# A change to a kernel

A Trainium2 kernel in Tile for eight cores. Each change is traced through the code before it is run; then its result is given, and at the end why.

## The inputs

From the reference program:

~~~python
kernel_name = 'mk_macaron_d1_jaxref_r8_c119d0'
~~~

The reference program's inputs, by name, type and shape, before any split over the cores:

~~~text
L0_attn_hidden_states: bfloat16 [4, 512, 256]
L0_attn_wq_a: bfloat16 [256, 64]
L0_attn_q_a_norm_w: bfloat16 [64]
L0_attn_wq_b: bfloat16 [64, 2048]
L0_attn_wkv_a: bfloat16 [256, 128]
L0_attn_kv_a_norm_w: bfloat16 [64]
L0_attn_wkv_b: bfloat16 [64, 2048]
L0_attn_wo: bfloat16 [1024, 256]
L0_ffn_gate_kernel: bfloat16 [256, 8]
L0_ffn_w0_kernel: bfloat16 [8, 256, 512]
L0_ffn_w1_kernel: bfloat16 [8, 256, 512]
L0_ffn_wo_kernel: bfloat16 [8, 512, 256]
~~~

## The kernel

This version passes the check below. Parts that the changes do not touch are left out, as marked.

~~~python
import contextlib
import functools
import math
import ml_dtypes
import numpy as np
import concourse.bass as bass
from concourse import mybir
from concourse.libnrt import (
    PhysicalAddress,
    get_dma_mask_from_physical,
    logical_to_physical_core_id,
)
P = 128
BF = mybir.dt.bfloat16
F32 = mybir.dt.float32
I32 = mybir.dt.int32
ACT = mybir.ActivationFunctionType
ALU = mybir.AluOpType
NE, EMB, MLP, NH, T = 8, 256, 512, 16, 256
NP = NH // 2
SCALE = 128 ** -0.5
KVW = 512 + 130
CAP = 64
CAP1 = 56
ALL = [list(range(8))]
EXPSET = "natural_log_exp_and_others"
def input_shard_spec():
    return {"L0_attn_hidden_states": (("core_a", "core_b"), "hbm", None)}
def _rope_tables():
    dim, seq, base, factor, orig = 64, 512, 10000.0, 40.0, 512
    def mscale(scale, m):
        return 1.0 if scale <= 1 else 0.1 * m * math.log(scale) + 1.0
# ... lines 33 to 35 left out
    def corr(n):
        return dim * math.log(orig / (n * 2 * math.pi)) / (2 * math.log(base))
# ... lines 38 to 49 left out
def _phys(logical, node):
    return logical_to_physical_core_id(logical, node, trn_type="TRN2")
def kernel(tc, ins, outs):
    nc = tc.nc
    V, S, G, PE, SP = nc.vector, nc.scalar, nc.gpsimd, nc.tensor, nc.sync
    ET = mybir.EngineType
# ... lines 56 to 81 left out
    ):
        peer = ap_.tile([P, KVW], BF, name="peer")
        gat = ap_.tile([P, 8, 2, EMB], BF, name="gat")
        dwarm = wp.tile([P, 512], BF, name="dwarm")
# ... lines 86 to 91 left out
        x_sb = ap_.tile([P, 2, EMB], BF, name="x_sb")
        cst = wp.tile([P, 320], BF, name="cst")
        idb, tri, iota = cst[:, 0:128], cst[:, 128:256], cst[:, 256:320]
        SP.dma_start(out=x_sb[:, 0, :], in_=x_in[0, 0:P])
        wg16 = wp.tile([P, 2, NE], BF, name="wg16")
        S.dma_start(out=x_sb[:, 1, :], in_=x_in[0, P:T])
        S.dma_start(out=cst[:], in_=cst_d[:, :])
        wgf = wp.tile([P, 2, 2, NE], F32, name="wgf")
        ones = wp.tile([P, P], BF, name="ones")
        idf = wp.tile([P, P], F32, name="idf")
        G.memset(ones[:], 1.0)
        w0 = [wp.tile([P, 2, MLP], BF, name=f"w0_{e}") for e in range(NE)]
        w1 = [wp.tile([P, 2, MLP], BF, name=f"w1_{e}") for e in range(NE)]
        wo = [wp.tile([P, 4, EMB], BF, name=f"wo_{e}") for e in range(NE)]
        def load_expert(e, out_proj=True):
            SP.dma_start(out=w0[e][:], in_=ins["L0_ffn_w0_kernel"][e].rearrange("(k p) m -> p k m", p=P))
            SP.dma_start(out=w1[e][:], in_=ins["L0_ffn_w1_kernel"][e].rearrange("(k p) m -> p k m", p=P))
            if out_proj:
                load_out(e)
        def load_out(e):
            SP.dma_start(out=wo[e][:], in_=ins["L0_ffn_wo_kernel"][e].rearrange("(k p) m -> p k m", p=P))
        wqn = wp.tile([64, NH, 64], BF, name="wqn")
        WA = wp.tile([P, 4, 4, 64], BF, name="WA")
        wkn = wp.tile([64, NH, 64], BF, name="wkn")
        wvn = wp.tile([64, NH, 64], BF, name="wvn")
        wao = wp.tile([P, NP, EMB], BF, name="wao")
        wa = wp.tile([P, 2, 192], BF, name="wa")
        wac = wp.tile([P, 2, 256], BF, name="wac")
        nw = wp.tile([P, 2], BF, name="nw")
        ktab = wp.tile([P, 2, 2, 64], F32, name="ktab")
        qtab = wp.tile([P, 3, T], F32, name="qtab")
# ... lines 123 to 147 left out
        mhalf = wp.tile([P, 2], F32, name="mhalf")
        eps5 = wp.tile([P, 1], F32, name="eps5")
        nmu = wp.tile([P, 2], F32, name="nmu")
        dum = wp.tile([P, 8], F32, name="dum")
        kc = wp.tile([P, 2], BF, name="kc")
# ... lines 153 to 156 left out
        def table(func, dep):
            S.activation(out=dum[0:1, 0:1], in_=dep, func=func)
        def rsqrt_pool(dst, var, eps):
            ve = wk.tile(list(var.shape), F32, name="ve")
            V.tensor_scalar(out=ve[:], in0=var, scalar1=eps, scalar2=None, op0=ALU.add)
            G.tensor_tensor(out=dst, in0=ve[:], in1=mhalf[:, 0:var.shape[1]], op=ALU.pow)
        def rsqrt_act(dst, var, eps):
            ln = wk.tile(list(var.shape), F32, name="lnv")
            S.activation(out=ln[:], in_=var, func=ACT.Ln, bias=eps[:])
            S.activation(out=dst, in_=ln[:], func=ACT.Exp, scale=-0.5)
        def warm(n, cols=512):
            t = ps.tile([P, 512], F32, name="h")
            for _ in range(n):
                PE.matmul(out=t[:, 0:cols], lhsT=dwarm[:, 0:128], rhs=dwarm[:, 0:cols], start=True, stop=True)
        def ln_stats(src):
            st = wk.tile([P, 6], F32, name="bnst")
            mv = wk.tile([P, 2], F32, name="mv")
            V.bn_stats(out=st[:], in_=src)
            V.bn_aggr(out=mv[:], in_=st[:])
            return mv
        fsl = ap_.tile([P, 2, T], BF, name="fsl")
        fit = ap_.tile([P, 4, T], BF, name="fit")
        fs = ap_.tile([P, 32], F32, name="fs")
        class Ffn:
            def __init__(self, src, tag, final):
                self.src, self.tag, self.final = src, tag, final
                self.acc = [src[:, t, :] for t in range(2)]
                def pair(shape, dt, name):
                    return [ap_.tile(shape, dt, name=f"{name}{tag}{t}") for t in range(2)]
                self.xTT = ap_.tile([P, 2, 2, P], BF, name="xT" + tag)
# ... lines 187 to 191 left out
                self.ohwT = pair([P, 4, P], BF, "ohwT")
                self.its, self.h1, self.ys, self.mv = {}, {}, {}, {}
                self.gt, self.xg, self.yp, self.th = {}, {}, {}, {}
                self.sx = None
                self.cap = CAP1 if tag == "a" else CAP
                self.itp = [ap_.tile([P, 4, P], BF, name=f"it{tag}{e}") if e else None for e in range(4 if tag == "a" else NE)]
                if tag == "a":
                    self.itp[0] = ap_.tile([P, 4, P], BF, name="ita0")
                    for it in self.itp:
                        G.memset(it[:].rearrange("p m (a c) -> p m a c", a=2)[:, :, :, CAP1:CAP], 0.0)
                self.yp[0] = [wk.tile([P, EMB], BF, name=f"yp{t}") for t in range(2)]
                for t in range(2):
                    G.memset(self.yp[0][t][64 * t:64 * t + 64], 0.0)
            def stats(self, t):
                mv = ln_stats(self.src[:, t, :])
                rstd = wk.tile([P, 2], F32, name="rstd")
                rsqrt_pool(rstd[:, 0:1], mv[:, 1:2], 1e-5)
                self.mv[t] = mv, rstd
            def rhalf(self, t):
                rstd = self.mv[t][1]
                G.tensor_scalar(out=rstd[:, 1:2], in0=rstd[:, 0:1], scalar1=-0.5, scalar2=None, op0=ALU.mult)
            def norm(self, t):
                mv, rstd = self.mv[t]
                V.tensor_scalar(out=self.xh[t][:], in0=self.src[:, t, :], scalar1=mv[:, 0:1], scalar2=rstd[:, 0:1],
                                op0=ALU.subtract, op1=ALU.mult)
            def flip(self, t, cp=None, big=False):
                pT = ps.tile([P, 2, P], BF, name="h") if big else pm.tile([P, 2, P], BF, name="m")
                for k in range(2):
                    PE.transpose(out=pT[:, k, :], in_=self.xh[t][:, k * P:(k + 1) * P], identity=idb)
                (cp or V.tensor_copy)(out=self.xT[t], in_=pT[:])
            def gate_t(self, t, cp):
                pT = pm.tile([P, 2, P], self.src.dtype, name="m")
                for k in range(2):
                    PE.transpose(out=pT[:, k, :], in_=self.src[:, t, k * P:(k + 1) * P], identity=idb if self.src.dtype == BF else idf[:])
                cp(out=self.gT[t][:], in_=pT[:])
            def gate_mm(self, t):
                lgp = self.gt[t] = pm.tile([P, NE], F32, name="m")
                for k in range(2):
                    PE.matmul(out=lgp[:], lhsT=self.gT[t][:, k, :], rhs=wgf[:, t, k, :], start=(k == 0), stop=(k == 1))
            def gate_a(self, t):
                m8 = wk.tile([P, 8], F32, name="m8")
                V.max(out=m8[:], in_=self.gt[t][:])
                self.gt[t] = self.gt[t], m8
            def gate_b(self, t, th=True):
                lg, m8 = self.gt[t]
                V.tensor_scalar(out=self.mkb[t][:], in0=lg[:], scalar1=m8[:, 1:2], scalar2=0.25, op0=ALU.is_ge, op1=ALU.mult)
                self.lgm = getattr(self, "lgm", {})
                lgs = wk.tile([P, NE], F32, name="lgs")
                V.tensor_copy(out=lgs[:], in_=lg[:])
                self.lgm[t] = lgs, m8
                if th:
                    self.gate_th(t)
            def gate_th(self, t):
                lg, m8 = self.lgm[t]
                rstd = self.mv[t][1]
                nb = wk.tile([P, 1], F32, name="nb")
                V.tensor_scalar(out=nb[:], in0=m8[:, 0:1], scalar1=m8[:, 1:2], scalar2=rstd[:, 1:2], op0=ALU.add, op1=ALU.mult)
                self.th[t] = wk.tile([P, NE], F32, name="th")
                S.activation(out=self.th[t][:], in_=lg[:], func=ACT.Tanh, bias=nb[:], scale=rstd[:, 0:1])
            def gate_p(self, t):
                pos = pm.tile([P, NE], F32, name="m")
                PE.matmul(out=pos[:], lhsT=tri, rhs=self.mkb[t][:], start=True, stop=True)
                self.gt[t] = pos
            def gate_c(self, t):
                pos = self.gt[t]
                pm_ = wk.tile([P, NE], BF, name="posm")
                V.scalar_tensor_tensor(out=pm_[:], in0=self.mkb[t][:], scalar=-128.0, in1=pos[:], op0=ALU.mult, op1=ALU.add)
                self.gt[t] = pm_
            def gate_w(self, t):
                V.scalar_tensor_tensor(out=self.cw[t][:], in0=self.th[t][:], scalar=1.0, in1=self.mkb[t][:], op0=ALU.add, op1=ALU.mult)
            def gate_d(self, t):
                V.tensor_tensor(out=self.oh[t][:], in0=iota.unsqueeze(1).to_broadcast([P, NE, CAP]),
                                in1=self.gt[t][:].unsqueeze(2).to_broadcast([P, NE, CAP]), op=ALU.is_equal)
            def gate_e(self, t):
                G.tensor_tensor(out=self.ohw[t][:], in0=self.oh[t][:],
                                in1=self.cw[t][:].unsqueeze(2).to_broadcast([P, NE, CAP]), op=ALU.mult)
            def flip_oh(self, t):
                pT = pm.tile([P, 4, P], BF, name="m")
                for p in range(4):
                    PE.transpose(out=pT[:, p, :], in_=self.ohw[t][:, 2 * p:2 * p + 2, :].rearrange("p a b -> p (a b)"), identity=idb)
                V.tensor_copy(out=self.ohwT[t][:], in_=pT[:])
            def _hid(self, key, e, rhs, mid=None):
                for w, wt in enumerate((w0[e], w1[e])):
                    hp = ps.tile([P, 4, P], F32, name="h")
# ... lines 276 to 278 left out
                                      start=(k == 0), stop=(k == 1))
                    if w == 0:
                        sl = self.sl = wk.tile([P, 4, P], BF, name="sl")
                        S.activation(out=sl[:], in_=hp[:], func=ACT.Silu)
                        if mid is not None:
                            mid()
                self.h1[key] = hp, sl
            def hid_part(self, hp, wt, t, ms):
                for m in ms:
                    for k in range(2):
                        PE.matmul(out=hp[:, m, :], lhsT=wt[:, k, m * P:(m + 1) * P], rhs=self.xT[t][:, k, :],
                                  start=(k == 0), stop=(k == 1))
            def hid(self, e, t, mid=None):
                self._hid((e, t), e, lambda k: self.xT[t][:, k, :], mid)
            def mul(self, *key):
                hp, sl = self.h1.pop(key)
                it = self.its[key] = wk.tile([P, 4, P], BF, name="it")
                V.tensor_tensor(out=it[:], in0=hp[:], in1=sl[:], op=ALU.mult)
            def proj(self, *key):
                it = self.its.pop(key)
                if key not in self.ys:
                    self.ys[key] = pm.tile([P, EMB], F32, name="m")
                y = self.ys[key]
                for m in range(4):
                    PE.matmul(out=y[:], lhsT=it[:, m, :], rhs=wo[key[0]][:, m, :], start=(m == 0), stop=(m == 3))
            def add(self, e, t):
                y = self.ys.pop((e, t))
                dst = wk.tile([P, EMB], F32, name="accs")
                col = e ^ t
                V.scalar_tensor_tensor(out=dst[:], in0=y[:], scalar=self.cw[t][:, col:col + 1], in1=self.acc[t],
                                       op0=ALU.mult, op1=ALU.add)
                self.acc[t] = dst[:]
            def gather(self, p):
                xg = pm.tile([P, 2, 2, P], F32, name="m")
                first = 1 if p == 0 else 0
                for t in range(2):
                    for k in range(2):
                        for i in range(first, 2):
                            off = (i ^ t) * CAP
                            PE.matmul(out=xg[:, i, k, off:off + CAP1], lhsT=self.xh[t][:, k * P:(k + 1) * P],
                                      rhs=self.oh[t][:, 2 * p + (i ^ t), 0:CAP1], start=True, stop=True)
                x = self.xg[p] = wk.tile([P, 2, 2, P], BF, name="xgs")
                v = [a[:].rearrange("p i k (h c) -> p (i k) h c", c=CAP)[:, 2 * first:4, :, 0:CAP1] for a in (x, xg)]
                S.copy(out=v[0], in_=v[1])
            def shid(self, e):
                p, i = e // 2, e % 2
                def cut(a):
                    return a.rearrange("p (h c) -> p h c", c=CAP)[:, :, 0:CAP1]
                for w, wt in enumerate((w0[e], w1[e])):
                    hp = ps.tile([P, 4, P], F32, name="h")
                    for m in range(4):
                        for k in range(2):
                            PE.matmul(out=cut(hp[:, m, :]), lhsT=wt[:, k, m * P:(m + 1) * P], rhs=cut(self.xg[p][:, i, k, :]),
                                      start=(k == 0), stop=(k == 1))
                    if w == 0:
                        sl = wk.tile([P, 4, P], BF, name="sl")
                        S.activation(out=self.cut4(sl), in_=self.cut4(hp), func=ACT.Silu)
                self.h1[e,] = hp, sl
            def cut4(self, a):
                return a[:].rearrange("p m (h c) -> p (m h) c", c=CAP)[:, :, 0:CAP1]
            def smul(self, e):
                hp, sl = self.h1.pop((e,))
                it = self.its[e,] = self.itp[e % 4]
                V.tensor_tensor(out=self.cut4(it), in0=self.cut4(hp), in1=self.cut4(sl), op=ALU.mult)
            def gatherh(self, p, t):
                xg = pm.tile([P, 2, 2, CAP], F32, name="m")
                first = 1 if p == 0 else 0
                for k in range(2):
                    for i in range(first, 2):
                        PE.matmul(out=xg[:, i, k, :], lhsT=self.xh[t][:, k * P:(k + 1) * P],
                                  rhs=self.oh[t][:, 2 * p + (i ^ t), :], start=True, stop=True)
                x = self.xg[p, t] = wk.tile([P, 2, 2, CAP], BF, name="xgh")
                S.copy(out=x[:, first:2], in_=xg[:, first:2])
            def flowh(self, e, t):
                p, i = e // 2, e % 2
                hp = ps.tile([P, 2, 4, CAP], F32, name="h")
                for w, wt in enumerate((w0[e], w1[e])):
                    for m in range(4):
                        for k in range(2):
                            PE.matmul(out=hp[:, w, m, :], lhsT=wt[:, k, m * P:(m + 1) * P], rhs=self.xg[p, t][:, i, k, :],
                                      start=(k == 0), stop=(k == 1))
                sl = wk.tile([P, 4, CAP], BF, name="slh")
                S.activation(out=sl[:], in_=hp[:, 0], func=ACT.Silu)
                self.h1[e, t, "h"] = hp, sl
            def mulh(self, e, t):
                hp, sl = self.h1.pop((e, t, "h"))
                if (e,) not in self.its:
                    self.its[e,] = self.itp[e]
                off = (e % 2 ^ t) * CAP
                V.tensor_tensor(out=self.its[e,][:, :, off:off + CAP], in0=hp[:, 1], in1=sl[:], op=ALU.mult)
            def yout(self, e, cps=None):
                p, i = e // 2, e % 2
                y = self.ys.pop((e,))
                if i == 0:
                    self.yp[p] = [wk.tile([P, EMB], BF, name=f"yp{t}") for t in range(2)]
                yp = self.yp[p]
                cp = S.copy if self.tag == "b" else V.tensor_copy
                c0, c1 = cps or (cp, cp)
                c0(out=yp[1 - i][64:128], in_=y[64:128])
                c1(out=yp[i][0:64], in_=y[0:64])
            def scatter(self, p, ts=(0, 1)):
                if p == 0:
                    self.sx = pm.tile([P, 2, EMB], F32, name="m")
                for t in ts:
                    PE.matmul(out=self.sx[:, t, :], lhsT=self.ohwT[t][:, p, :], rhs=self.yp[p][t][:],
                              start=(p == 0 and t == 0), stop=(p == 3), skip_group_check=True)
            def finish(self, t):
                V.tensor_tensor(out=self.final[:, t, :], in0=self.sx[:, t, :], in1=self.acc[t], op=ALU.add)
            def flag(self, bad=None):
                fl = pm.tile([1, 48], F32, name="m")
                n = 14
                for lo, t, c0, c1 in ((0, 0, 1, 8), (7, 1, 2, 8), (13, 1, 0, 1)):
                    PE.matmul(out=fl[:, lo:lo + c1 - c0], lhsT=kc[:, 0:1], rhs=self.mkb[t][:, c0:c1], start=True, stop=True)
                if bad is not None:
                    n = 46
                    PE.matmul(out=fl[:, 14:46], lhsT=kc[:, 1:2], rhs=bad, start=True, stop=True)
                fi = ap_.tile([1, 1], I32, name="flag" + self.tag)
                V.tensor_reduce(out=fi[:], in_=fl[:, 0:n], axis=mybir.AxisListType.X, op=ALU.max)
                return fi
            def dense(self, experts, clear, hp=None):
                hp = hp or [[ps.tile([P, 2, T], F32, name="h") for _ in range(2)] for _ in range(2)]
                for e in experts:
                    for w, wt in enumerate((w0[e], w1[e])):
                        for m in range(4):
                            for k in range(2):
                                PE.matmul(out=hp[m // 2][w][:, m % 2, :].rearrange("p (t c) -> p t c", t=2),
                                          lhsT=wt[:, k, m * P:(m + 1) * P], rhs=self.xTT[:, :, k, :], start=(k == 0), stop=(k == 1))
                    for j in range(2):
                        S.activation(out=fsl[:], in_=hp[j][0][:], func=ACT.Silu)
                        V.tensor_tensor(out=fit[:, 2 * j:2 * j + 2, :], in0=hp[j][1][:], in1=fsl[:], op=ALU.mult)
                    for t in range(2):
                        y = hp[t][0][:, 0, :]
                        for m in range(4):
                            PE.matmul(out=y, lhsT=fit[:, m, t * P:(t + 1) * P], rhs=wo[e][:, m, :], start=(m == 0), stop=(m == 3))
                        col = e ^ t
                        V.scalar_tensor_tensor(out=self.acc[t], in0=y, scalar=self.cw[t][:, col:col + 1], in1=self.acc[t],
                                               op0=ALU.mult, op1=ALU.add)
                if clear:
                    V.memset(self.sx[:], 0.0)
                    for t in range(2):
                        V.memset(self.ohwT[t][:], 0.0)
            def regate(self, t, tp, lgt):
                lg, gp = lgt[:, 0, 0:NE], lgt[:, 1, :].rearrange("p (k c) -> p k c", k=2)
                V.bn_stats(out=fs[:, 0:6], in_=self.src[:, t, :])
                V.bn_aggr(out=fs[:, 6:8], in_=fs[:, 0:6])
                S.activation(out=fs[:, 9:10], in_=fs[:, 7:8], func=ACT.Ln, bias=eps5[:])
                S.activation(out=fs[:, 8:9], in_=fs[:, 9:10], func=ACT.Exp, scale=-0.5)
                V.tensor_scalar(out=self.xh[t][:], in0=self.src[:, t, :], scalar1=fs[:, 6:7], scalar2=fs[:, 8:9], op0=ALU.subtract, op1=ALU.mult)
                for k in range(2):
                    PE.transpose(out=tp[:, k, :], in_=self.xh[t][:, k * P:(k + 1) * P], identity=idb)
                    PE.transpose(out=gp[:, k, :], in_=self.src[:, t, k * P:(k + 1) * P], identity=idf[:])
                V.tensor_copy(out=self.xT[t], in_=tp[:, 0:2, :])
                V.tensor_copy(out=self.gT[t][:], in_=gp)
                for k in range(2):
                    PE.matmul(out=lg, lhsT=self.gT[t][:, k, :], rhs=wgf[:, t, k, :], start=(k == 0), stop=(k == 1))
                V.max(out=fs[:, 10:18], in_=lg)
                V.tensor_scalar(out=self.mkb[t][:], in0=lg, scalar1=fs[:, 11:12], scalar2=0.25, op0=ALU.is_ge, op1=ALU.mult)
                V.tensor_scalar(out=fs[:, 0:1], in0=fs[:, 10:11], scalar1=fs[:, 11:12], scalar2=-0.5, op0=ALU.add, op1=ALU.mult)
                V.tensor_scalar(out=fs[:, 0:1], in0=fs[:, 0:1], scalar1=fs[:, 8:9], scalar2=None, op0=ALU.mult)
                S.activation(out=fs[:, 24:32], in_=lg, func=ACT.Tanh, bias=fs[:, 0:1], scale=fs[:, 8:9])
                V.scalar_tensor_tensor(out=self.cw[t][:], in0=fs[:, 24:32], scalar=1.0, in1=self.mkb[t][:], op0=ALU.add, op1=ALU.mult)
                V.tensor_copy(out=self.acc[t], in_=self.src[:, t, :])
            def sum_sx(self, t):
                dst = wk.tile([P, EMB], F32, name="accs")
                V.tensor_tensor(out=dst[:], in0=self.sx[:, t, :], in1=self.acc[t], op=ALU.add)
                self.acc[t] = dst[:]
            def add_fin(self, e, t):
                col = e ^ t
                V.scalar_tensor_tensor(out=self.final[:, t, :], in0=self.ys.pop((e, t))[:], scalar=self.cw[t][:, col:col + 1],
                                       in1=self.acc[t], op0=ALU.mult, op1=ALU.add)
            def sparse(self, hooks):
                def flow(e):
                    self.shid(e)
                    self.smul(e)
                def down(e):
                    self.proj(e)
                    self.yout(e)
                def hook(k):
                    for fn in hooks.get(k, ()):
                        fn()
                self.gather(1)
                flow(1)
                hook(1)
                flow(2)
                hook(2)
                down(1)
                flow(3)
                hook(3)
                self.gather(2)
                self.scatter(0)
                down(2)
                flow(4)
                hook(4)
                down(3)
                flow(5)
                hook(5)
                self.gather(3)
                self.scatter(1)
                down(4)
                flow(6)
                hook(6)
                down(5)
                flow(7)
                self.scatter(2)
                hook(7)
        qsc = wp.tile([P, 1], F32, name="qsc")
        ksc = wp.tile([P, 2], F32, name="ksc")
        vsc = wp.tile([P, 1], F32, name="vsc")
        WB = wp.tile([P, 4, 2, 64], BF, name="WB")
        WkBD = wp.tile([P, NP, 128], BF, name="WkBD")
        WvBD = wp.tile([P, NP, 128], BF, name="WvBD")
        WqT = wp.tile([P, NP, 64], BF, name="WqT")
        Wvo = wp.tile([P, NP, EMB], BF, name="Wvo")
        def prep_pool():
            G.memset(eps5[:], 1e-5)
            for t in range(2):
                G.tensor_scalar(out=nmu[:, t:t + 1], in0=f1.mv[t][0][:, 0:1], scalar1=-1.0, scalar2=None, op0=ALU.mult)
            G.memset(WkBD[:], 0.0)
            G.memset(WvBD[:], 0.0)
            G.memset(ksc[:], 1.0)
        def prep_sc():
            G.tensor_scalar(out=qsc[:], in0=nw[:, 0:1], scalar1=8.0 * SCALE, scalar2=None, op0=ALU.mult)
            G.tensor_scalar(out=vsc[:], in0=nw[:, 1:2], scalar1=8.0, scalar2=None, op0=ALU.mult)
            G.tensor_scalar(out=ksc[64:128, 0:1], in0=nw[64:128, 1:2], scalar1=8.0, scalar2=None, op0=ALU.mult)
            G.tensor_scalar(out=ksc[0:64, 1:2], in0=nw[0:64, 1:2], scalar1=8.0, scalar2=None, op0=ALU.mult)
        def sum_wa():
            ws = pm.tile([P, 192], F32, name="m")
            for k in range(2):
                PE.matmul(out=ws[:], lhsT=ones[:], rhs=wa[:, k, :], start=(k == 0), stop=(k == 1))
            return ws
        def prep_wa(ws):
            V.scalar_tensor_tensor(out=wac[:, :, 0:192], in0=ws[:].unsqueeze(1).to_broadcast([P, 2, 192]), scalar=-1.0 / EMB,
                                   in1=wa[:], op0=ALU.mult, op1=ALU.add)
            raw = wac[:, :, 128:192].rearrange("p k (j o) -> p k j o", o=2)
            rot = wac[:, :, 192:256].rearrange("p k (j o) -> p k j o", o=2)
            G.tensor_scalar(out=rot[:, :, :, 0], in0=raw[:, :, :, 1], scalar1=-1.0, scalar2=None, op0=ALU.mult)
            G.tensor_copy(out=rot[:, :, :, 1], in_=raw[:, :, :, 0])
        def prep_wb(h0, h1):
            for h in range(2):
                qpe = WA[:, h0:h1, 3 * h, :].rearrange("r g (j o) -> r g j o", o=2)
                wb = WB[:, h0:h1, h, :].rearrange("r g (j o) -> r g j o", o=2)
                G.tensor_scalar(out=wb[:, :, :, 0], in0=qpe[:, :, :, 1], scalar1=-1.0, scalar2=None, op0=ALU.mult)
                G.tensor_copy(out=wb[:, :, :, 1], in_=qpe[:, :, :, 0])
        def prep_flip(src):
            tq = pm.tile([P, NP, 64], BF, name="m") if src is wqn else ps.tile([P, NP, 64], BF, name="h")
            for q in range(NP):
                PE.transpose(out=tq[:, q, :], in_=src[:, 2 * q:2 * q + 2, :].rearrange("r h d -> r (h d)"), identity=idb[0:64, 0:64])
            return tq
        def prep_bd(tq, dst, swap, cps):
            cps[0](out=dst[0:64, :, swap:swap + 64], in_=tq[0:64])
            cps[1](out=dst[64:128, :, 64 - swap:128 - swap], in_=tq[64:128])
        wsp = {}
        def prep_ws(g, evac=True):
            mp = wsp[g] = ps.tile([64, 4, 128], F32, name="h")
            for q in range(4):
                PE.matmul(out=mp[:, q, :], lhsT=WqT[:, g * 4 + q, :], rhs=WkBD[:, g * 4 + q, :], start=True, stop=True)
            if evac:
                WSc(g)
        def WSc(g):
            mp = wsp[g][:].rearrange("r (a p) n -> r a p n", p=2)
            for p in range(2):
                S.copy(out=WA[64 * p:64 * p + 64, g * 2:g * 2 + 2, 1:3, :].rearrange("r g b c -> r g (b c)"), in_=mp[:, :, p, :])
        def prep_wvo(g, act):
            vp = ps.tile([P, 2, EMB], F32, name="h")
            for q in range(2):
                PE.matmul(out=vp[:, q, :], lhsT=WvBD[:, g * 2 + q, :], rhs=wao[:, g * 2 + q, :], start=True, stop=True)
            if act:
                S.activation(out=Wvo[:, g * 2:g * 2 + 2, :], in_=vp[:], func=ACT.Copy, scale=vsc[:])
            else:
                V.tensor_scalar(out=Wvo[:, g * 2:g * 2 + 2, :], in0=vp[:], scalar1=vsc[:], scalar2=None, op0=ALU.mult)
        table(ACT.Silu, dum[0:1, 1:2])
        x1 = ap_.tile([P, 2, EMB], F32, name="x1")
        f1 = Ffn(x_sb, "a", x1)
        warm(7)
        f1.stats(0)
        f1.stats(1)
        f1.rhalf(0)
        f1.rhalf(1)
        f1.gate_t(0, S.copy)
        f1.gate_t(1, S.copy)
        wsum = pm.tile([P, NE], F32, name="m")
        for k in range(2):
# ... lines 561 to 564 left out
        for o in range(2):
            V.tensor_copy(out=wgf[:, 1].rearrange("p k (a o) -> p k a o", o=2)[:, :, :, o],
                          in_=wgf[:, 0].rearrange("p k (a o) -> p k a o", o=2)[:, :, :, 1 - o])
        warm(1)
        f1.flip(0, S.copy)
        f1.norm(1)
        f1.gate_mm(0)
        f1.flip(1, S.copy)
        f1.gate_mm(1)
        f1.gate_a(0)
        f1.hid(0, 0, mid=lambda: (f1.gate_b(0), f1.gate_p(0)))
# ... lines 576 to 584 left out
        f1.gate_w(0)
        f1.gate_w(1)
        f1.gate_e(0)
        f1.gate_e(1)
        G.tensor_copy(out=idf[:], in_=idb)
        f1.gather(0)
        f1.mul(0, 1)
        fl1 = f1.flag()
        prep_pool()
        x2T = ap_.tile([P, 2, 2, P], BF, name="x2T")
        mine = ap_.tile([P, KVW], BF, name="mine")
        cm = mine[:, 512:642].rearrange("p (t c) -> p t c", t=2)
        keyT = mine[:, 0:512].rearrange("p (h k) -> p h k", h=2)
        qcp = ap_.tile([P, 2, 2, 64], BF, name="qcp")
        kcat = ap_.tile([P, 2, 192], BF, name="kcat")
        kAB = ap_.tile([P, 2, 2, 64], F32, name="kAB")
        qlT = ap_.tile([P, 2, P], BF, name="qlT")
        ssq = ap_.tile([P, 2, 2], F32, name="ssq")
        rst = ap_.tile([P, 2, 2], F32, name="rst")
        junk = ap_.tile([P, 2, 2, 64], F32, name="junk")
        xc = ap_.tile([P, 2, EMB], BF, name="xc")
        lats, latp, st2, lnv = {}, {}, {}, {}
        G.memset(cm[:, :, 64:65], 1.0)
        ve2 = ap_.tile([P, 2], F32, name="ve2")
        rs2 = ap_.tile([P, 2], F32, name="rs2")
        epq = ap_.tile([P, 2], F32, name="epq")
        def lat_aggr(t):
            mv = wk.tile([P, 2], F32, name="mv")
            V.bn_aggr(out=mv[:], in_=st2[t][:])
            V.tensor_scalar(out=ve2[:, t:t + 1], in0=mv[:, 1:2], scalar1=1e-5, scalar2=None, op0=ALU.add)
        def lat_rs():
            G.tensor_tensor(out=rs2[:], in0=ve2[:], in1=mhalf[:], op=ALU.pow)
            V.tensor_scalar(out=epq[:], in0=ve2[:], scalar1=64e-6, scalar2=None, op0=ALU.mult)
        def lat_center(t):
            S.activation(out=xc[:, t, :], in_=x1[:, t, :], func=ACT.Identity, bias=nmu[:, t:t + 1])
        def lat_stats(t):
            st2[t] = wk.tile([P, 6], F32, name="bnst")
            V.bn_stats(out=st2[t][:], in_=x1[:, t, :])
        def lat_flip(t, cp):
            pT = pm.tile([P, 2, P], BF, name="m")
            for k in range(2):
                PE.transpose(out=pT[:, k, :], in_=xc[:, t, k * P:(k + 1) * P], identity=idb)
            cp(out=x2T[:, t], in_=pT[:])
        def lat_mm(t):
            lq = lats[t] = pm.tile([P, P], F32, name="m")
            lp = latp[t] = ps.tile([P, 2, 64], F32, name="h")
            for k in range(2):
                PE.matmul(out=lq[:], lhsT=x2T[:, t, k, :], rhs=wac[:, k, 0:128], start=(k == 0), stop=(k == 1))
            for k in range(2):
                PE.matmul(out=lp[:].rearrange("p c d -> p (c d)"), lhsT=x2T[:, t, k, :], rhs=wac[:, k, 128:256], start=(k == 0), stop=(k == 1))
        def lat_sq(t):
            for i in range(2):
                S.activation(out=junk[:, t, i], in_=lats[t][:, i * 64:i * 64 + 64], func=ACT.Square, accum_out=ssq[:, t, i:i + 1])
        def lat_ln(t):
            lnv[t] = wk.tile([P, 2], F32, name="lnv")
            S.activation(out=lnv[t][:], in_=ssq[:, t, :], func=ACT.Ln, bias=epq[:, t:t + 1])
        def lat_exp(t):
            S.activation(out=rst[:, t, :], in_=lnv[t][:], func=ACT.Exp, scale=-0.5)
        def lat_pe(t):
            V.scalar_tensor_tensor(out=kAB[:, t], in0=latp[t][:], scalar=rs2[:, t:t + 1], in1=ktab[:, t], op0=ALU.mult, op1=ALU.mult)
        def lat_pa(t):
            V.tensor_tensor(out=kcat[:, t, :].rearrange("p (a d) -> p a d", d=64)[:, 0:3:2, :],
                            in0=kAB[:, t, 0:1, :].to_broadcast([P, 2, 64]), in1=kAB[:, t, 1:2, :].to_broadcast([P, 2, 64]), op=ALU.add)
        def lat_scale_q(t):
            V.tensor_scalar(out=qcp[:, t], in0=lats[t][:, 0:64].unsqueeze(1).to_broadcast([P, 2, 64]), scalar1=rst[:, t, 0:1], scalar2=None, op0=ALU.mult)
        def lat_scale_k(t):
            V.tensor_scalar(out=kcat[:, t, 64:128], in0=lats[t][:, 64:128], scalar1=rst[:, t, 1:2], scalar2=None, op0=ALU.mult)
        def lat_cm(t):
            G.tensor_copy(out=cm[:, t, 0:64], in_=kcat[:, t, 64:128])
        def lat_k(t, act):
            kT = pm.tile([P, 2, P], BF, name="m")
            PE.transpose(out=kT[:, 0, :], in_=kcat[:, t, 0:128], identity=idb)
            PE.transpose(out=kT[:, 1, :], in_=kcat[:, t, 64:192], identity=idb)
            for h in range(2):
                dst = keyT[:, h, t * P:(t + 1) * P]
                if act:
                    S.activation(out=dst, in_=kT[:, h, :], func=ACT.Copy, scale=ksc[:, h:h + 1])
                else:
                    V.tensor_scalar(out=dst, in0=kT[:, h, :], scalar1=ksc[:, h:h + 1], scalar2=None, op0=ALU.mult)
        def lat_q(t):
            qT = pm.tile([P, P], BF, name="m")
            PE.transpose(out=qT[:], in_=qcp[:, t].rearrange("p a d -> p (a d)"), identity=idb)
            S.activation(out=qlT[:, t, :], in_=qT[:], func=ACT.Copy, scale=qsc[:])
        def guard1():
            rv1 = nc.values_load(fl1[0:1, 0:1], engines=[ET.PE, ET.Activation, ET.DVE])
            for lo, hi in ((1, 5), (5, 8)):
                with tc.If(rv1 > CAP1, preferred_fallthrough_block=False):
                    f1.dense(range(lo, hi), hi == 8)
                    S.preload_act_table_set(EXPSET)
        fl = {}
        def flips(**kw):
            for k, w in kw.items():
                fl[k] = prep_flip(w)
        hooks1 = {
            1: [lambda: f1.proj(0, 0), lambda: f1.flip_oh(0), lambda: f1.proj(0, 1)],
            2: [lambda: f1.add(0, 0), lambda: f1.flip_oh(1)],
            3: [lambda: f1.add(0, 1)],
        }
        f1.sparse(hooks1)
        S.preload_act_table_set(EXPSET)
        f1.proj(6)
        wsm = sum_wa()
        f1.proj(7)
        f1.yout(6, (S.copy, S.copy))
        prep_wa(wsm)
        f1.yout(7, (S.copy, S.copy))
        flips(q=wqn)
        f1.scatter(3)
        guard1()
        S.copy(out=WqT[:], in_=fl["q"][:])
        f1.finish(0)
        f1.finish(1)
        lat_center(0)
        lat_center(1)
        flips(k=wkn)
        lat_stats(0)
        lat_stats(1)
        qt = ap_.tile([P, 2, 2, NP, P], BF, name="qt")
        ex = {}
        ctxT = [ap_.tile([P, NP, P], BF, name=f"ctxT{t}") for t in range(2)]
        rcs = ap_.tile([P, 8, 4], F32, name="rcs")
        rcl = ap_.tile([P, 32], F32, name="rcl")
        bad = ap_.tile([P, 32], BF, name="bad")
        x2 = ap_.tile([P, 2, EMB], F32, name="x2")
        ctxn = {}
        def qprep(u, add_eng):
            t, g = u // 4, u % 4
            rb = [pm.tile([P, 3, P], F32, name="m") for _ in range(2)]
            wa4 = WA[:, g].rearrange("r b c -> r (b c)")
            for i, w in enumerate((wa4[:, 0:128], wa4[:, 128:256], WB[:, g].rearrange("r h c -> r (h c)"))):
                for p in range(2):
                    lo = 64 * p
                    PE.matmul(out=rb[p][:, i, :], lhsT=w[lo:lo + 64], rhs=qlT[lo:lo + 64, t, :], start=True, stop=True)
            ts = slice(t * P, (t + 1) * P)
            tb = wk.tile([P, 2, P], BF, name="tb")
            for p in range(2):
                V.tensor_tensor(out=tb[:, p], in0=rb[p][:, 2, :], in1=qtab[:, 2, ts], op=ALU.mult)
                V.tensor_tensor(out=qt[:, t, :, 2 * g + p, :], in0=rb[p][:, 0:2, :], in1=qtab[:, 0:2, ts], op=ALU.mult)
            gs = slice(2 * g, 2 * g + 2)
            for h in range(2):
                hs = slice(64 * h, 64 * h + 64)
                add_eng.tensor_tensor(out=qt[hs, t, h, gs, :], in0=qt[hs, t, h, gs, :], in1=tb[hs], op=ALU.add)
        def score(u, s, kv):
            t, g = u // 4, u % 4
            x = ex[u, s] = wk.tile([P, 2, 2, 2, P], BF, name=f"ex{s}")
            for kt in range(2):
                sc = ps.tile([P, 2, 2, P], F32, name="h")
                for h in range(2):
                    PE.matmul(out=sc[:, h], lhsT=kv[:, h * T + kt * P:h * T + (kt + 1) * P],
                              rhs=qt[:, t, h, 2 * g:2 * g + 2, :], start=True, stop=True)
                S.activation(out=x[:, kt], in_=sc[:], func=ACT.Exp)
        def ctx(u):
            cx = pm.tile([P, 2, 2, 65], F32, name="m")
            for p in range(2):
                for h in range(2):
                    for j in range(4):
                        kv = (mine, peer)[j // 2]
                        PE.matmul(out=cx[:, p, h, :], lhsT=ex[u, j // 2][:, j % 2, h, p, :],
                                  rhs=kv[:, 512 + (j % 2) * 65:512 + (j % 2) * 65 + 65],
                                  start=(j == 0), stop=(j == 3))
            rc = rcs[:, u, :].rearrange("p (a b c) -> p a b c", a=2, b=2)
            V.reciprocal(out=rc, in_=cx[:, :, :, 64:65])
            cn = ctxn[u] = wk.tile([P, 2, 2, 64], BF, name="ctxn")
            V.tensor_tensor(out=cn[:], in0=cx[:, :, :, 0:64], in1=rc.to_broadcast([P, 2, 2, 64]), op=ALU.mult)
        def flipc(u, cp=V.tensor_copy, big=False):
            t, g = u // 4, u % 4
            cT = ps.tile([P, 2, P], BF, name="h") if big else pm.tile([P, 2, P], BF, name="m")
            for p in range(2):
                PE.transpose(out=cT[:, p, :], in_=ctxn[u][:, p].rearrange("p h d -> p (h d)"), identity=idb)
            cp(out=ctxT[t][:, 2 * g:2 * g + 2, :], in_=cT[:])
        aos = {}
        def wvo(t, g0, g1):
            if g0 == 0:
                aos[t] = ps.tile([P, EMB], F32, name="h") if t else pm.tile([P, EMB], F32, name="m")
            for q in range(2 * g0, 2 * g1):
                PE.matmul(out=aos[t][:], lhsT=ctxT[t][:, q, :], rhs=Wvo[:, q, :], start=(q == 0), stop=(q == NP - 1))
            if g1 == 4:
                V.tensor_tensor(out=x2[:, t, :], in0=aos[t][:], in1=x1[:, t, :], op=ALU.add)
        def exact_attention(sc, tp):
            fx = fsl[:].rearrange("p a (b c) -> p (a b) c", c=P)
            fxT = fit[:, 0:2, :].rearrange("p a (b c) -> p (a b) c", c=P)
            fc = ap_.tile([P, 2, 64], BF, name="fc")
            fm = ap_.tile([P, 2], F32, name="fm")
            for t in range(2):
                for q in range(NP):
                    for h in range(2):
                        for i, kv in enumerate((mine, peer)):
                            PE.matmul(out=sc[:, i, :], lhsT=qt[:, t, h, q, :], rhs=kv[:, h * T:(h + 1) * T], start=True, stop=True)
                        V.tensor_reduce(out=fm[:, 0:1], in_=sc[:], axis=mybir.AxisListType.XY, op=ALU.max)
                        V.tensor_scalar(out=fm[:, 0:1], in0=fm[:, 0:1], scalar1=-1.0, scalar2=None, op0=ALU.mult)
                        S.activation(out=fx, in_=sc[:].rearrange("p a b -> p (a b)").rearrange("p (j k) -> p j k", k=P),
                                     func=ACT.Exp, bias=fm[:, 0:1])
                        for j in range(4):
                            PE.transpose(out=tp[:, j, :], in_=fx[:, j, :], identity=idb)
                        V.tensor_copy(out=fxT, in_=tp[:])
                        for j in range(4):
                            c0 = 512 + (j % 2) * 65
                            PE.matmul(out=sc[:, 0, 0:65], lhsT=fxT[:, j, :], rhs=(mine, peer)[j // 2][:, c0:c0 + 65],
                                      start=(j == 0), stop=(j == 3))
                        V.reciprocal(out=fm[:, 1:2], in_=sc[:, 0, 64:65])
                        V.tensor_scalar(out=fc[:, h, :], in0=sc[:, 0, 0:64], scalar1=fm[:, 1:2], scalar2=None, op0=ALU.mult)
                    PE.transpose(out=tp[:, 0, :], in_=fc[:].rearrange("p h d -> p (h d)"), identity=idb)
                    V.tensor_copy(out=ctxT[t][:, q, :], in_=tp[:, 0, :])
                for q in range(NP):
                    PE.matmul(out=sc[:, 1, :], lhsT=ctxT[t][:, q, :], rhs=Wvo[:, q, :], start=(q == 0), stop=(q == NP - 1))
                V.tensor_tensor(out=x2[:, t, :], in0=sc[:, 1, :], in1=x1[:, t, :], op=ALU.add)
        lat_flip(0, S.copy)
        lat_aggr(0)
        lat_aggr(1)
        lat_rs()
        prep_wb(0, 1)
        lat_flip(1, V.tensor_copy)
        warm(2)
        prep_bd(fl["k"], WkBD, 0, (S.copy, V.tensor_copy))
        lat_mm(0)
        lat_mm(1)
        warm(1)
        prep_ws(0, False)
        prep_sc()
# ... lines 804 to 814 left out
        flips(v=wvn)
        warm(2)
        lat_scale_q(0)
        lat_scale_k(0)
# ... lines 819 to 822 left out
        qprep(0, V)
        prep_bd(fl["v"], WvBD, 0, (S.copy, S.copy))
        lat_k(1, True)
        prep_ws(1)
# ... lines 827 to 845 left out
        f2 = Ffn(x2, "b", fin)
        for u in range(1, 8):
            if u + 1 < 8:
                score(u + 1, 0, mine)
            if u == 1:
                lat_q(1)
            if u <= 3:
                prep_wvo(u, False)
            if u == 6:
                wvo(0, 3, 4)
                f2.stats(0)
                f2.rhalf(0)
            if u < 7:
                ctx(u - 1)
            score(u, 1, peer)
            if u == 7:
                table(ACT.Silu, ex[7, 1][0:1, 1, 0, 0, 0:1])
                f2.norm(0)
                ctx(6)
            if u + 3 < 8:
                qprep(u + 3, G)
            if u == 7:
                f2.gate_mm(0)
                f2.gate_a(0)
                f2.gate_b(0, False)
                ctx(7)
                wvo(1, 0, 1)
                flipc(5, S.copy, True)
                f2.flip(0, None, True)
                flipc(6, S.copy, True)
            elif u >= 2:
                flipc(u - 2)
            if u == 5:
                wvo(0, 0, 3)
            if u == 6:
                f2.gate_t(0, V.tensor_copy)
        f2.gate_p(0)
        f2.gate_c(0)
        wvo(1, 1, 2)
        flipc(7)
        f2.gate_d(0)
        f2.hid(0, 0, mid=lambda: (wvo(1, 2, 4), f2.gatherh(0, 0), f2.gatherh(1, 0)))
        f2.stats(1)
        f2.rhalf(1)
        f2.gate_t(1, S.copy)
        f2.flowh(1, 0)
        f2.mul(0, 0)
        f2.gate_mm(1)
        f2.gate_th(0)
        f2.gate_a(1)
        f2.gate_b(1, False)
        f2.flowh(2, 0)
        f2.mulh(1, 0)
        f2.gate_w(0)
        f2.gate_e(0)
        f2.gate_p(1)
        f2.gatherh(2, 0)
        f2.gate_c(1)
        f2.norm(1)
        f2.flowh(3, 0)
        f2.mulh(2, 0)
        f2.gate_d(1)
        f2.proj(0, 0)
        f2.gatherh(3, 0)
        f2.mulh(3, 0)
        f2.flowh(4, 0)
        f2.gatherh(0, 1)
        f2.gatherh(1, 1)
        f2.flowh(5, 0)
        f2.mulh(4, 0)
        f2.flowh(1, 1)
        f2.mulh(5, 0)
        f2.flip_oh(0)
        f2.flowh(6, 0)
        f2.mulh(1, 1)
        f2.gate_th(1)
        f2.gatherh(2, 1)
        f2.flowh(2, 1)
        f2.proj(1)
        f2.yout(1)
        f2.mulh(6, 0)
        f2.gate_w(1)
        f2.gate_e(1)
        f2.flowh(7, 0)
        f2.mulh(2, 1)
        f2.flip(1)
        f2.flowh(3, 1)
        f2.mulh(7, 0)
        f2.proj(2)
        f2.mulh(3, 1)
        f2.yout(2)
        f2.add(0, 0)
        rflat = rcs[:].rearrange("p a b -> p (a b)")
        G.tensor_scalar(out=rcl[:], in0=rflat, scalar1=1e-20, scalar2=1e20, op0=ALU.max, op1=ALU.min)
        V.tensor_tensor(out=bad[:], in0=rcl[:], in1=rflat, op=ALU.not_equal)
        f2.flip_oh(1)
        f2.flowh(4, 1)
        f2.proj(3)
        f2.mulh(4, 1)
        f2.yout(3)
        f2.gatherh(3, 1)
        f2.flowh(5, 1)
        fl2 = f2.flag(bad[:])
        f2.scatter(0)
        f2.proj(4)
        f2.mulh(5, 1)
        f2.yout(4)
        f2.flowh(6, 1)
        rv2 = nc.values_load(fl2[0:1, 0:1], engines=[ET.PE, ET.Activation, ET.DVE])
        f2.scatter(1)
        f2.proj(5)
        f2.mulh(6, 1)
        f2.yout(5)
        f2.flowh(7, 1)
        f2.proj(6)
        f2.mulh(7, 1)
        f2.scatter(2)
        f2.yout(6)
        hp0 = ps.tile([P, 4, P], F32, name="h")
        f2.hid_part(hp0, w0[0], 1, range(4))
        sl01 = wk.tile([P, 4, P], BF, name="sl")
        S.activation(out=sl01[:], in_=hp0[:], func=ACT.Silu)
        f2.proj(7)
        y7 = f2.ys[7,]
        f2.yout(7)
        hps = [ps.tile([P, 4, P], F32, name="h") for _ in range(2)]
        for k in range(2):
            f2.hid_part(hps[k], w1[0], 1, range(2 * k, 2 * k + 2))
        f2.scatter(3, (0,))
        y01 = f2.ys[0, 1] = y7
        it01 = wk.tile([P, 4, P], BF, name="it")
        accs = list(f2.acc)
        V.tensor_tensor(out=it01[:, 0:2], in0=hps[0][:, 0:2], in1=sl01[:, 0:2], op=ALU.mult)
        with tc.If(rv2 <= CAP, preferred_fallthrough_block=True) as ok:
            f2.finish(0)
            V.tensor_tensor(out=it01[:, 2:4], in0=hps[1][:, 2:4], in1=sl01[:, 2:4], op=ALU.mult)
            for m in range(4):
                if m == 2:
                    f2.scatter(3, (1,))
                PE.matmul(out=y01[:], lhsT=it01[:, m, :], rhs=wo[0][:, m, :], start=(m == 0), stop=(m == 3))
        with ok.Else():
            f2.acc = accs
            hp = [[ps.tile([P, 2, T], F32, name="h"), ps.tile([P, 2, T], F32, name="h")],
                  [ps.tile([P, 2, T], F32, name="h"), pm.tile([P, 2, T], F32, name="m")]]
            sc = hp[0][0]
            tp = pm.tile([P, 4, P], BF, name="m")
            exact_attention(sc, tp)
            f2.regate(0, tp, sc)
            f2.regate(1, tp, sc)
            f2.dense(range(NE), False, hp)
            V.tensor_copy(out=fin[:, 0, :], in_=f2.acc[0])
            V.memset(f2.sx[:, 1, :], 0.0)
            V.memset(y01[:], 0.0)
        f2.sum_sx(1)
        f2.add_fin(0, 1)
        for arm in tc.SwitchCoreId([ET.Pool], n=512):
            lg_ = arm.logical
            r = lg_ % 8
            if r == 0:
                n_in = 0
                for o in range(1, 8):
                    src = _phys(lg_ + o, arm.node_id_4)
                    n_in += get_dma_mask_from_physical(src, int(arm) % 128).bit_count()
                cc.wait_inc(rv_o0, n_in, acquire=[gat[:, :, 0, :]])
                cc.wait_inc(rv_o1, n_in, acquire=[gat[:, :, 1, :]])
                continue
            dst = _phys(lg_ - r, arm.node_id_4)
            pa = PhysicalAddress.from_phys(dst, node_id=arm.node_id_4)
            mask = get_dma_mask_from_physical(int(arm) % 128, dst)
            for t, sem in ((0, rv_o0), (1, rv_o1)):
                cc.remote_dma(gat[:, r, t, :], fin[:, t, :], remote_sem=sem, pid=pa.pnc, routing_id=arm.pa.rid, dma_engine_mask=mask)
        ov = out.rearrange("b (h t p) e -> p (b h) t e", h=2, p=P)
        SP.dma_start(out=ov[:, :, 0], in_=gat[:, :, 0, :])
        S.dma_start(out=ov[:, :, 1], in_=gat[:, :, 1, :])
~~~

## The check

Each version is built for the chip and then run in the instruction-level simulator with its race detector on. The run must end, and the outputs must be finite and agree with the reference within bounds. A version can fail by a data race, a semaphore race, a deadlock, NaN or inf, wrong values, a read of memory that it has not written, or a refusal by the build. The simulator fills memory that was never written with NaN and refuses most reads of bytes that still belong to an earlier tile. Tile gives a tile its slot at its first write; tiles of one tag take their slots in the order in which the code first writes them, while other ready work may be reordered; a deadlock over slots is found when the kernel is built.

## Change 1, to the kernel above

~~~diff
--- before.py
+++ after.py
@@ -683,11 +683,12 @@
         f1.sparse(hooks1)
         S.preload_act_table_set(EXPSET)
         f1.proj(6)
+        f1.proj(7)
         wsm = sum_wa()
-        f1.proj(7)
         f1.yout(6, (S.copy, S.copy))
+        f1.yout(7, (S.copy, S.copy))
         prep_wa(wsm)
-        f1.yout(7, (S.copy, S.copy))
+        warm(4)
         flips(q=wqn)
         f1.scatter(3)
         guard1()
@@ -946,32 +947,34 @@
         f2.gatherh(3, 1)
         f2.flowh(5, 1)
         fl2 = f2.flag(bad[:])
-        f2.scatter(0)
+        f2.scatter(0, (0,))
         f2.proj(4)
         f2.mulh(5, 1)
         f2.yout(4)
         f2.flowh(6, 1)
         rv2 = nc.values_load(fl2[0:1, 0:1], engines=[ET.PE, ET.Activation, ET.DVE])
-        f2.scatter(1)
+        f2.scatter(1, (0,))
         f2.proj(5)
         f2.mulh(6, 1)
         f2.yout(5)
         f2.flowh(7, 1)
         f2.proj(6)
         f2.mulh(7, 1)
-        f2.scatter(2)
+        f2.scatter(2, (0,))
         f2.yout(6)
+        f2.proj(7)
+        y7 = f2.ys[7,]
+        f2.yout(7)
         hp0 = ps.tile([P, 4, P], F32, name="h")
         f2.hid_part(hp0, w0[0], 1, range(4))
         sl01 = wk.tile([P, 4, P], BF, name="sl")
         S.activation(out=sl01[:], in_=hp0[:], func=ACT.Silu)
-        f2.proj(7)
-        y7 = f2.ys[7,]
-        f2.yout(7)
         hps = [ps.tile([P, 4, P], F32, name="h") for _ in range(2)]
-        for k in range(2):
-            f2.hid_part(hps[k], w1[0], 1, range(2 * k, 2 * k + 2))
+        f2.hid_part(hps[0], w1[0], 1, range(2))
         f2.scatter(3, (0,))
+        for p in range(3):
+            f2.scatter(p, (1,))
+        f2.hid_part(hps[1], w1[0], 1, range(2, 4))
         y01 = f2.ys[0, 1] = y7
         it01 = wk.tile([P, 4, P], BF, name="it")
         accs = list(f2.acc)
~~~

### Trace

1. The hunks in order.
   - Hunk 1 (end of `f1.sparse`): `f1.proj(7)` moves above `sum_wa()`, so tag "m" in `pm` is first written y6, y7, ws instead of y6, ws, y7. `f1.yout(7, ...)` moves above `prep_wa(wsm)`. `warm(4)` adds one "h" tile and four matmuls.
   - Hunk 2a: `f2.scatter(0)`, `(1)`, `(2)` become `(p, (0,))`. They touch `f2.sx`, `ohwT[0]` and `yp[p][0]`.
   - Hunk 2b: `proj(7)`, `y7` and `yout(7)` move above `hp0`.
   - Hunk 2c: `hid_part(hps[0], ...)`, then `scatter(3,(0,))`, then `for p in range(3): f2.scatter(p, (1,))`, then `hid_part(hps[1], ...)`.

2. Hunk 1, tag "m". Could y7 need a slot that only ws frees, or the reverse? y6 is read by `f1.yout(6, (S.copy, S.copy))`, y7 by `f1.yout(7, ...)`, and ws by `prep_wa(wsm)`. None of these readers waits for a later "m" tile. The tiles live together are `f1.sx`, y6, y7 and ws. In the old order the same four could be live, because y6's copies were traced after `f1.proj(7)`. No cycle appears.

3. Hunk 1, data. `proj(7)` pops `its[7,]`, which `flow(7)` inside `sparse` set through `smul`. It has been written before the move. `yout(7)` has i = 1 and writes `yp[3][0][64:128]` and `yp[3][1][0:64]`; `yout(6)` created `yp[3]` and writes the other halves. `f1.scatter(3)` still follows both. `prep_wa` reads ws and `wa` only, so moving it after the copies loses nothing.

4. Hunk 1, `warm(4)`. It writes `t[:, 0:512]` of an "h" tile: 512 fp32, one 2 KiB bank, with `start=True, stop=True`, from `dwarm`. Nobody reads the result. `flips(q=wqn)` takes an "m" tile. The earlier code calls `warm(7)` on the same operands. Closed.

5. Hunk 2a, accumulation flags. `scatter` runs `start=(p == 0 and t == 0)`. sx is [P, 2, 256] fp32 = 2048 bytes, a full bank. `scatter(0,(0,))` has t = 0, so start is set: all bits of the bank are cleared and columns 0..255 are overwritten. p = 1, 2, 3 at t = 0 then add to those columns. The t = 1 half, columns 256..511, stays with clear bits. If the t = 1 matmuls came to this same bank, the first would overwrite and the rest would add, so the late order alone would be sound.

6. Hunk 2c, first trip. Does `scatter(0, (1,))` come to the same bank? The method begins:
   `if p == 0:`
   `self.sx = pm.tile([P, 2, EMB], F32, name="m")`
   The test is on p alone, not on t. The first call, `scatter(0,(0,))`, creates tile A. The trip p = 0 of the new loop calls `scatter(0, (1,))`, creates tile B under the same tag and rebinds `f2.sx` to B. Tile A holds the complete t = 0 sum and no name refers to it any more.

7. Trips p = 0, 1, 2 on B. Each writes `self.sx[:, 1, :]`, columns 256..511. For p = 0, t = 1 `start` is False; for p = 1 and 2 it is False too. Thus no matmul with start ever touches B. The Trainium skill's PSUM page says a matmul without `first_mm` adds where the bit is set and overwrites where it is clear, so the result in B's second half depends on what the slot's earlier tenant left. A tenant such as y ([P, 256], start set) leaves bits 256..511 clear; a 512-column tenant may leave them set. That part depends on slot history.

8. B's first half. Who writes `sx[:, 0, :]` after the rebinding? `scatter(3,(0,))` is traced before the loop and goes to A. The remaining writers are `f2.scatter(3, (1,))` in the If arm, with t = 1, and `V.memset(f2.sx[:, 1, :], 0.0)` in the Else arm, also half 1. No instruction writes columns 0..255 of B.

9. Readers of B's first half. In the taken arm `with tc.If(rv2 <= CAP, ...)` the first statement is `f2.finish(0)`, which is
   `V.tensor_tensor(out=self.final[:, t, :], in0=self.sx[:, t, :], in1=self.acc[t], op=ALU.add)`
   with t = 0. It reads all 256 columns of B's unwritten half on 128 partitions. The bytes are those of an earlier "m" tenant, or never written. If they were not refused, `fin[:, 0, :]` would be wrong, since A's experts' sum is dropped.

10. Does this read run? rv2 is the maximum of the counts and the bad flag against CAP = 64. The arm with `preferred_fallthrough_block=True` is the ordinary one. Only a count overflow goes to Else, which does not call `finish(0)`.

11. Slots of `yp`. `yp[p][1]` must now live until the new loop, so four tiles of tag yp1 (p = 0..3) are live when `yout(6)` first writes `yp[3][1]`. Before, `scatter(0)` and `scatter(1)` freed the first two early. If `wk` had fewer than four slots, that copy would wait for `scatter(0,(1,))`, which follows `y7` in "m" order and could form a cycle. The pool declarations are left out. The printed code offers a hint: xgh tiles (2,0), (3,0), (0,1) and (1,1) are all gathered before `flowh(5, 0)` reads (2,0), which is four in traced order, though reordering could lower that need. The question stays open, leaning towards enough slots.

12. "m" slots for B. A's last accessor is `scatter(3,(0,))`, traced before B's first write, so A can be released. y7 remains live as `y01`. Two long-lived tiles remain, as before, so B by itself adds no lasting demand.

13. Hunk 2b. `proj(7)` pops `its[7,]`, complete after `f2.mulh(7, 1)`, which is still earlier. `y7 = f2.ys[7,]` precedes `yout(7)`, which pops it. `y01` is overwritten later with `start=(m == 0)`, and the yout copies are its earlier readers, so the write-after-read is visible to the tile history. Splitting `hid_part` keeps `hps[0][:, 0:2]` and `hps[1][:, 2:4]` written before the multiplications. Closed.

14. Weighing. The rebinding of `f2.sx` at `scatter(0, (1,))` is certain, whatever the schedule. `finish(0)` then reads a half tile that nobody wrote in this tile's life. A slot deadlock over yp1 is possible and would be met earlier, at the build, but rests on unprinted buffer counts. The accumulate onto stale bits is of the same kind as the main fault. The forecast is a read of unwritten or foreign bytes.

Verdict before the run: it reads memory that it has not written, or goes out of bounds (chance of passing: 2 in 100).

### Result

The version read memory that it had not written, or went out of bounds.

~~~text
concourse.bass_interp.WorkerFailure: Worker process crashed during simulation: 1 (exit code 1), 2 (exit code 1), 3 (exit code 1), 4 (exit code 1), 5 (exit code 1), 6 (exit code 1), 7 (exit code 1), 8 (exit code 1)
Worker 1 raised RuntimeError: Attempt to read data for psum tensor m_2652 (id: 192) accessed memory that's potentially conflicting with
- m_2589 (line 300, id: 185)
(The other workers' errors are in this exception's `raised`, and on stderr.)
~~~

## Trying a fix

Steps 6 and 9 found it. `m_2652` in the message is the second `sx` tile, whose first half `f2.finish(0)` reads. Counted from the left-out marks, line 300 is the `pm.tile` line in `proj`, so `m_2589` is an earlier `y` tile. Only a `scatter` covering t = 0 may allocate.

~~~diff
--- before.py
+++ after.py
@@ -378,5 +378,5 @@
                 c1(out=yp[i][0:64], in_=y[0:64])
             def scatter(self, p, ts=(0, 1)):
-                if p == 0:
+                if p == 0 and 0 in ts:
                     self.sx = pm.tile([P, 2, EMB], F32, name="m")
                 for t in ts:
~~~

Both halves now stay in one bank, cleared by the start at p = 0, t = 0, so the later t = 1 products overwrite once and then add. `finish(0)` reads the complete first half. One "m" tile fewer is allocated, and the build already accepted the four live yp1 tiles. What remains is a slot or ordering fault hidden behind the stopped read, since the first tile now lives to the end; that seems unlikely. Chance of passing: 91 in 100.

The patched version passed the check.

The run confirms that the patched version passes the whole check, though it was not run on a chip. The patch cures the fault: both halves of `sx` share one tile again, and `finish(0)` reads the sum written there. It adds no order beyond that and keeps every hunk of change 1, including the late t = 1 scatters. No run tested a hunk alone.

## Why change 1 failed

The deciding rule, no read of bytes that an earlier tile still holds, comes from the stated check and the message. Before the change, `scatter(0)` was called once for both halves, so the test `if p == 0:` allocated a single tile. A chip would be harmed too: by the code, `fin[:, 0, :]` would take stale data in place of the sparse experts' sum (not run).

The trace in hindsight. Steps 6, 8 and 9 decided it. One side remark is false: step 10 says that only a count overflow goes to Else, but `f2.flag(bad[:])` puts the bad flag into the same maximum, so a bad softmax sum is meant to lead there too. The forecast does not rest on it. The result settles step 11's doubt: the simulation began, so the build found no slot deadlock over yp1, and the patched version keeps the same late t = 1 scatters. That step rested on left-out pool declarations. Step 7 rightly left accumulation onto stale bits to the slot's history. The tenant in the message is a y tile, the case that step 7 calls clean, because its start matmul clears the bank's bits; no run shows the values. The patched version does not depend on that history, since half 1 shares the bank cleared by `scatter(0, (0,))`.

To carry over. When a helper that allocates its tile on a first-index test is split into several calls, check that the test fires once over all the calls; otherwise the name is rebound to a fresh tile and the part already written is lost.
